# A change to a kernel

A Trainium2 kernel in Tile. Each change is traced through the code before it is run; then its result is given, and at the end why.

## The inputs

The reference program's inputs, by name, type and shape:

~~~text
x: float32 [16, 128, 1024]
ctx_4096: float32 [16, 128, 1024]
g_xattn: float32 [1]
g_ffn: float32 [1]
L0_xattn_Wq: float32 [1024, 1024]
L0_xattn_Wk: float32 [1024, 256]
L0_xattn_Wv: float32 [1024, 256]
L0_xattn_Wo: float32 [1024, 1024]
L0_ffn_W_gate: float32 [2752, 1024]
L0_ffn_W_up: float32 [2752, 1024]
L0_ffn_W_down: float32 [1024, 2752]
~~~

## The kernel

This version passes the check below.

~~~python
import math
from contextlib import ExitStack
import concourse.bass as bass
import concourse.tile as tile
from concourse import bass_isa, mybir
from concourse._compat import with_exitstack
from concourse.bass import ts
from concourse.masks import make_identity
F32 = mybir.dt.float32
F32R = mybir.dt.float32r
AF = mybir.ActivationFunctionType
ALU = mybir.AluOpType
PSUM = bass.MemoryType.PSUM
DRAM = bass.MemoryType.DRAM
P = 128
NTOK = 2048
D = 1024
KT = D // P
FF = 2752
NFT = 22
HALF = FF - 21 * P
KV = 8
G = 4
HD = 32
TB = 512
VW = 3 * HD
OW = 48
NBLK = NTOK // TB
BPB = TB // P
EPS = 1e-5
PACE = 1.0
EB = 1
SCALE = 1.0 / math.sqrt(HD)
CHUNKS = (range(0, 6), range(6, 12), range(12, 18), range(18, 22))
@with_exitstack
def flamingo_kernel(ctx: ExitStack, tc: tile.TileContext, x, ctxt, gx, gf, wqkv, wo, wgu, wd, out):
    nc = tc.nc
    def pool(name, side=None, space=None):
        kw = {"name": name, "bufs": 1}
        if side:
            kw["side"] = side
        if space:
            kw["space"] = space
        return tc.tile_pool(**kw)
    cst = ctx.enter_context(pool("cst", "left"))
    dr = ctx.enter_context(pool("dr", None, DRAM))
    psA = ctx.enter_context(pool("psA", None, PSUM))
    ap = ctx.enter_context(pool("ap", "left"))
    sh = ctx.enter_context(pool("sh", "right"))
    ident = cst.tile([P, P], F32, name="ident")
    make_identity(nc, ident)
    mhalf = cst.tile([P, 1], F32, name="mhalf")
    nc.gpsimd.memset(mhalf, -0.5)
    ones = cst.tile([P, 1], F32, name="ones")
    nc.gpsimd.memset(ones, 1.0)
    gate = cst.tile([P, 2], F32, name="gate")
    nc.sync.dma_start(gate[:, 0:1], gx.partition_broadcast(P))
    nc.sync.dma_start(gate[:, 1:2], gf.partition_broadcast(P))
    tg = cst.tile([P, 2], F32, name="tg")
    nc.scalar.activation(tg, gate, AF.Tanh)
    qd, kd, vd, od, x1d, xhd, xld = ([None] * NBLK for _ in range(7))
    for t in range(NBLK):
        qd[t] = dr.tile([KV // 2, 2, HD, 2 * G, TB], F32, name=f"qd{t}")
        kd[t] = dr.tile([2, HD, KV, TB], F32, name=f"kd{t}")
        od[t] = dr.tile([BPB, OW, G, KV // 2, 2 * P], F32, name=f"od{t}")
        vd[t] = dr.tile([TB, KV * VW], F32, name=f"vd{t}")
        x1d[t] = dr.tile([TB, D], F32, name=f"x1d{t}")
        xhd[t] = dr.tile([P, KT, TB], F32, name=f"xhd{t}")
        xld[t] = dr.tile([P, KT, TB], F32, name=f"xld{t}")
    def f32(a):
        return a.bitcast(F32)
    def split(h, l, src):
        nc.scalar.copy(h, src)
        nc.vector.tensor_tensor(l, src, f32(h), ALU.subtract)
    def mm3(ps, lh, ll, rh, rl, first, last):
        nc.tensor.matmul(ps, lh, rh, start=first, stop=False)
        nc.tensor.matmul(ps, lh, rl, start=False, stop=False)
        nc.tensor.matmul(ps, ll, rh, start=False, stop=last)
    def layernorm(sp, xt, xn, eng):
        st = sp.tile([P, 2, 6], F32, name="bst", tag="bst", bufs=2)
        for i in range(2):
            nc.vector.bn_stats(st[:, i, :], xt[:, ts(i, 512)])
        mv = sp.tile([P, 2], F32, name="mv", tag="mv", bufs=2)
        nc.vector.bn_aggr(mv, st)
        ve = sp.tile([P, 1], F32, name="ve", tag="ve", bufs=2)
        nc.vector.tensor_scalar(ve, mv[:, 1:2], EPS, None, ALU.add)
        rs = sp.tile([P, 1], F32, name="rs", tag="rs", bufs=2)
        nc.gpsimd.tensor_tensor(rs, ve, mhalf, ALU.pow)
        eng.tensor_scalar(xn, xt, mv[:, 0:1], rs, ALU.subtract, ALU.mult)
    def weight(sp, src, pre="w", n=D, bufs=2):
        raw = sp.tile([P, n], F32, name=pre + "raw", tag=pre + "raw", bufs=2)
        wh = sp.tile([P, n], F32R, name=pre + "h", tag=pre + "h", bufs=bufs)
        wl = sp.tile([P, n], F32R, name=pre + "l", tag=pre + "l", bufs=bufs)
        nc.scalar.dma_start(raw, src)
        split(wh, wl, raw)
        return wh, wl
    def project(pp, ps_, t):
        ch = sh.tile([P, KT, TB], F32R, name="ah", tag="ah")
        cl = sh.tile([P, KT, TB], F32R, name="al", tag="al")
        for k in range(KT):
            raw = pp.tile([P, TB], F32, name="craw", tag="craw", bufs=2)
            (nc.gpsimd if t else nc.scalar).dma_start(raw, ctxt[ts(k, P), ts(t, TB)])
            split(ch[:, k, :], cl[:, k, :], raw)
        qh = pp.tile([P, KT, TB], F32R, name="qh", tag="qh")
        ql = pp.tile([P, KT, TB], F32R, name="ql", tag="ql")
        xs = {}
        def normed(b):
            xs[b] = pp.tile([P, D], F32, name="xt", tag="xt", bufs=2)
            (nc.gpsimd if t else nc.scalar).dma_start(xs[b], x[ts(t * BPB + b, P), :])
            layernorm(pp, xs[b], xs[b], nc.vector)
        def transposed(b):
            for q in range(2):
                pt = ps_.tile([P, 4, P], F32, name="mm", tag="mm", bufs=3)
                for i in range(4):
                    nc.tensor.transpose(pt[:, i, :], xs[b][:, ts(4 * q + i, P)], ident)
                s = (slice(None), slice(4 * q, 4 * q + 4), ts(b, P))
                split(qh[s], ql[s], pt)
        def heads(w, ah, al, dst):
            wh, wl = w
            ps = ps_.tile([P, TB], F32, name="mm", tag="mm", bufs=3)
            for k in range(KT):
                mm3(ps, wh[:, ts(k, P)], wl[:, ts(k, P)], ah[:, k, :], al[:, k, :], k == 0, k == KT - 1)
            e = pp.tile([P, 2, TB], F32R, name="e", tag="e", bufs=EB)
            split(e[:, 0, :], e[:, 1, :], ps)
            nc.scalar.dma_start(dst.rearrange("s d h t -> (d h) s t"), f32(e))
        def values(b, wv):
            ps = ps_.tile([P, TB], F32, name="mm", tag="mm", bufs=3)
            for k in range(KT):
                wh, wl = wv[k // 4]
                s = ts(k % 4, 256)
                mm3(ps[:, :256], ch[:, k, ts(b, P)], cl[:, k, ts(b, P)], wh[:, s], wl[:, s], k == 0, k == KT - 1)
            vt = pp.tile([P, KV, VW], F32R, name="vt", tag="vt")
            pv = ps[:, :256].rearrange("p (h d) -> p h d", d=HD)
            split(vt[:, :, 2 * HD :], vt[:, :, :HD], pv)
            nc.gpsimd.tensor_copy(vt[:, :, HD : 2 * HD], ones.unsqueeze(2).to_broadcast([P, KV, HD]))
            nc.scalar.dma_start(vd[t][ts(b, P), :], f32(vt).rearrange("p h d -> p (h d)"))
        for f in range(2):
            w = weight(sh, wqkv[8 + f])
            if f == 0:
                normed(0)
                normed(1)
            heads(w, ch, cl, kd[t][:, ts(f, HD // 2)])
            transposed(f)
            normed(2 + f)
        wv = [weight(sh, wqkv[10 + i]) for i in range(2)]
        values(0, wv)
        values(1, wv)
        transposed(2)
        values(2, wv)
        transposed(3)
        values(3, wv)
        for f in range(8):
            heads(weight(sh, wqkv[f]), qh, ql, qd[t][f // 2, :, ts(f % 2, HD // 2)])
    def load_batch(t, b):
        bt = ts(b, P)
        ks = ap.tile([96, KV, P], F32R, name="ks", tag="ks")
        nc.sync.dma_start(f32(ks[:HD]), kd[t][0, :, :, bt])
        nc.sync.dma_start(f32(ks[HD:]), kd[t].rearrange("s d h t -> (s d) h t")[:, :, bt])
        vt = ap.tile([P, KV, VW], F32R, name="vta", tag="vta")
        nc.sync.dma_start(f32(vt).rearrange("p h d -> p (h d)"), vd[t][bt, :])
        return ks, vt
    def load_heads(t, b, c):
        qs = ap.tile([96, 2 * G, P], F32R, name="qs", tag="qs", bufs=2)
        src = qd[t][c, :, :, :, ts(b, P)]
        nc.sync.dma_start(f32(qs[: 2 * HD]), src.rearrange("s d h t -> (s d) h t"))
        nc.sync.dma_start(f32(qs[2 * HD :]), src[0])
        return qs
    def attend(t, extra=None):
        todo = [(b, c) for b in range(BPB) for c in range(KV // 2)]
        batches, heads = {}, {}
        def prefetch(n):
            if n < len(todo):
                b, c = todo[n]
                if c == 0:
                    batches[b] = load_batch(t, b)
                heads[n] = load_heads(t, b, c)
        def scores(n):
            prefetch(n + 1)
            b, c = todo[n]
            ks, _ = batches[b]
            qs = heads.pop(n)
            pt = ap.tile([P, 2, TB], F32, name="dt", tag="dt", bufs=3)
            for j in range(2):
                ps = psA.tile([P, TB], F32, name="sc", tag="sc")
                nc.tensor.matmul(ps, ks[:, 2 * c + j, :], qs[:, ts(j, G), :], start=True, stop=True)
                ss = pt[:, j, :]
                nc.scalar.copy(ss, ps)
                mx = ap.tile([P, TB], F32, name="mx", tag="mx", bufs=2)
                nc.gpsimd.partition_all_reduce(mx, ss, P, bass_isa.ReduceOp.max)
                nc.vector.tensor_tensor(ss, ss, mx, ALU.subtract)
            nc.scalar.activation(pt, pt, AF.Exp, scale=SCALE)
            return pt
        prefetch(0)
        yield
        probs = {0: scores(0)}
        for b2 in range(BPB // 2):
            oh = ap.tile([P, KV, 2, P], F32R, name="oh", tag="oh")
            ol = ap.tile([P, KV, 2, P], F32R, name="ol", tag="ol")
            for bi in range(2):
                b = 2 * b2 + bi
                for c in range(KV // 2):
                    n = 4 * b + c
                    if n + 1 < len(todo):
                        probs[n + 1] = scores(n + 1)
                    _, vt = batches[b]
                    pt = probs.pop(n)
                    os_ = ap.tile([OW, G, 2, P], F32, name="os", tag="os", bufs=2)
                    for j in range(2):
                        ph = ap.tile([P, TB], F32R, name="ph", tag="ph", bufs=2)
                        pl = ap.tile([P, TB], F32R, name="pl", tag="pl", bufs=2)
                        split(ph, pl, pt[:, j, :])
                        po = (extra if extra and j else psA).tile([P, TB], F32, name="av", tag="av")
                        h = 2 * c + j
                        nc.tensor.matmul(po[:VW], vt[:, h, :], ph, start=True, stop=False)
                        nc.tensor.matmul(po[:VW], vt[:, h, :], pl, start=False, stop=True)
                        oj = os_[:, :, j, :]
                        po = po.rearrange("p (g t) -> p g t", g=G)
                        nc.scalar.copy(oj, po[:OW])
                        nc.vector.tensor_tensor(oj[:HD], po[2 * HD : VW], oj[:HD], ALU.add)
                    nc.sync.dma_start(od[t][b, :, :, c, :], os_.rearrange("d g j t -> d g (j t)"))
                    yield
                oraw = ap.tile([P, KV, P], F32, name="oraw", tag="oraw", bufs=2)
                nc.sync.dma_start(oraw, od[t][b, :HD].rearrange("d g c (j t) -> (d g) (c j) t", j=2))
                rc = ap.tile([P, 32], F32, name="rc", tag="rc", bufs=2)
                nc.sync.dma_start(rc, od[t][b, HD].rearrange("g c (r x) -> (g c r) x", x=32))
                nc.vector.reciprocal(rc, rc)
                rd = dr.tile([G, KV * P], F32, name="rd", tag="rd", bufs=2)
                nc.sync.dma_start(rd.rearrange("g (r x) -> (g r) x", x=32), rc)
                rr = ap.tile([P, KV, P], F32, name="rr", tag="rr")
                for g in range(G):
                    nc.sync.dma_start(rr[g::G].rearrange("p h t -> p (h t)"), rd[g].partition_broadcast(HD))
                nc.vector.tensor_tensor(oraw, oraw, rr, ALU.mult)
                split(oh[:, :, bi, :], ol[:, :, bi, :], oraw)
            x1 = [ap.tile([P, D], F32, name="x1", tag="x1", bufs=2) for _ in range(2)]
            for bi in range(2):
                nc.scalar.dma_start(x1[bi], x[ts(t * BPB + 2 * b2 + bi, P), :])
            for dh in range(2):
                acc = [psA.tile([P, TB], F32, name="ao", tag="ao", bufs=2) for _ in range(2)]
                for kv in range(KV):
                    wh, wl = weight(ap, wo[kv, :, ts(dh, TB)], "wo", TB, 3)
                    for bi in range(2):
                        mm3(acc[bi], oh[:, kv, bi, :], ol[:, kv, bi, :], wh, wl, kv == 0, kv == KV - 1)
                    if kv % 2:
                        yield
                for bi in range(2):
                    s = x1[bi][:, ts(dh, TB)]
                    nc.vector.scalar_tensor_tensor(s, acc[bi], tg[:, 0:1], s, ALU.mult, ALU.add)
            for bi in range(2):
                b = 2 * b2 + bi
                nc.sync.dma_start(x1d[t][ts(b, P), :], x1[bi])
                xn = x1[bi]
                layernorm(ap, xn, xn, nc.vector)
                for q in range(2):
                    pt = psA.tile([P, 4, P], F32, name="ao", tag="ao", bufs=2)
                    for i in range(4):
                        nc.tensor.transpose(pt[:, i, :], xn[:, ts(4 * q + i, P)], ident)
                    eh = ap.tile([P, 4, P], F32R, name="woh", tag="woh", bufs=3)
                    el = ap.tile([P, 4, P], F32R, name="wol", tag="wol", bufs=3)
                    split(eh, el, pt)
                    nc.sync.dma_start(xhd[t][:, ts(q, 4), ts(b, P)], f32(eh))
                    nc.sync.dma_start(xld[t][:, ts(q, 4), ts(b, P)], f32(el))
                yield
    def arrive(tiles, t, ks):
        for dst, src in zip(tiles, (xhd, xld)):
            nc.gpsimd.dma_start(f32(dst[:, ks, :]), src[t][:, ks, :])
    def room():
        return [sh.tile([P, KT, TB], F32R, name=n, tag=n) for n in ("ah", "al")]
    def feed(fp, ps_, t, own, ahead):
        ah, al = own
        yr = fp.tile([P, BPB, D], F32, name="yr", tag="yr")
        def proj(unit):
            wh, wl = weight(sh, wgu[unit])
            ps = ps_.tile([P, TB], F32, name="mm", tag="mm", bufs=4)
            for k in range(KT):
                mm3(ps, wh[:, ts(k, P)], wl[:, ts(k, P)], ah[:, k, :], al[:, k, :], k == 0, k == KT - 1)
            return ps
        for ci, chunk in enumerate(CHUNKS):
            hs = {}
            for f in chunk:
                n = P if f < 21 else HALF
                sg = fp.tile([P, TB], F32, name="sg", tag="sg", bufs=2)
                hh = fp.tile([P, TB], F32R, name="hh", tag="hh", bufs=7)
                hl = fp.tile([P, TB], F32R, name="hl", tag="hl", bufs=7)
                pg = proj(2 * f)
                nc.scalar.activation(sg[:n], pg[:n], AF.Silu)
                if f < 21:
                    yield
                    pu = proj(2 * f + 1)
                    nc.vector.tensor_tensor(sg, pu, sg, ALU.mult)
                    split(hh, hl, sg)
                else:
                    up = fp.tile([P, TB], F32, name="up", tag="up")
                    nc.scalar.copy(up[:n], pg[n:])
                    nc.vector.tensor_tensor(sg[:n], up[:n], sg[:n], ALU.mult)
                    split(hh[:n], hl[:n], sg[:n])
                    nc.vector.tensor_copy(hh[n:], f32(hl[:n]))
                hs[f] = hh, hl
                yield
            fs = list(chunk)
            if ci == len(CHUNKS) - 1 and t + 1 < NBLK:
                yield True
                ahead.extend(room())
            for dh in range(2):
                acc = [ps_.tile([P, TB], F32, name="mm", tag="mm", bufs=4) for _ in range(BPB)]
                for u in range(0, len(fs), 2):
                    raw = sh.tile([P, D], F32, name="wraw", tag="wraw", bufs=2)
                    wh = sh.tile([P, D], F32R, name="wh", tag="wh", bufs=2)
                    wl = sh.tile([P, D], F32R, name="wl", tag="wl", bufs=2)
                    if fs[u + 1] < 21:
                        nc.scalar.dma_start(
                            raw.rearrange("p (u d) -> p u d", u=2),
                            wd[ts(fs[u] // 2, 2 * P), ts(dh, TB)].rearrange("(u p) d -> p u d", p=P),
                        )
                    else:
                        nc.scalar.dma_start(raw[:, :TB], wd[ts(fs[u], P), ts(dh, TB)])
                        for z in range(2):
                            nc.scalar.dma_start(raw[ts(z, HALF), TB:], wd[21 * P :, ts(dh, TB)])
                    split(wh, wl, raw)
                    if ci == 0 and u == 2:
                        nc.gpsimd.dma_start(
                            yr[:, :, ts(dh, TB)], x1d[t][:, ts(dh, TB)].rearrange("(b p) d -> p b d", p=P)
                        )
                    if ahead:
                        arrive(ahead, t + 1, ts(2 * dh + u // 2, 2))
                    for i in range(2):
                        f = fs[u + i]
                        hh, hl = hs[f]
                        first, last = u + i == 0, u + i == len(fs) - 1
                        s = ts(i, TB)
                        for b in range(BPB):
                            if f < 21:
                                mm3(acc[b], hh[:, ts(b, P)], hl[:, ts(b, P)], wh[:, s], wl[:, s], first, last)
                            else:
                                nc.tensor.matmul(acc[b], hh[:, ts(b, P)], wh[:, s], start=first, stop=False)
                                nc.tensor.matmul(acc[b], hh[:HALF, ts(b, P)], wl[:HALF, s], start=False, stop=last)
                    yield
                for b in range(BPB):
                    s = yr[:, b, ts(dh, TB)]
                    nc.vector.scalar_tensor_tensor(s, acc[b], tg[:, 1:2], s, ALU.mult, ALU.add)
                    if ci == len(CHUNKS) - 1:
                        nc.gpsimd.dma_start(out[ts(t * BPB + b, P), ts(dh, TB)], s)
    with pool("pp", "right") as pp, pool("ps0", None, PSUM) as ps0:
        project(pp, ps0, 0)
        for _ in attend(0, ps0):
            pass
        for t in range(1, NBLK):
            project(pp, ps0, t)
    with pool("fp", "right") as fp, pool("ps1", None, PSUM) as ps1:
        own = room()
        for k in range(KT // 2):
            arrive(own, 0, ts(k, 2))
        follow = attend(1)
        next(follow)
        for t in range(NBLK):
            ahead = []
            due = 0.0
            for done in feed(fp, ps1, t, own, ahead):
                if done:
                    for _ in follow:
                        pass
                    follow = attend(t + 2) if t + 2 < NBLK else iter(())
                    next(follow, None)
                    continue
                if ahead:
                    continue
                due += PACE
                while due >= 1:
                    next(follow, None)
                    due -= 1
            own = ahead
def kernel(**inputs):
    import numpy as np
    import concourse.bacc as bacc
    from concourse.bass_utils import run_bass_kernel_spmd as run
    c = np.ascontiguousarray
    w = {k[3:]: np.asarray(v) for k, v in inputs.items() if k.startswith("L0_")}
    def units(a):
        return c(a.reshape(KT, P, -1, P).transpose(2, 1, 0, 3).reshape(-1, P, D))
    def heads(a):
        return c(a.reshape(D, -1, 8, HD).transpose(0, 1, 3, 2).reshape(D, -1))
    g, u = w["ffn_W_gate"].T, w["ffn_W_up"].T
    n = 21 * P
    gu = np.empty((43, P, D), np.float32)
    gu[0:42:2] = units(c(g[:, :n]))
    gu[1:42:2] = units(c(u[:, :n]))
    gu[42:] = units(np.concatenate([g[:, n:], u[:, n:]], axis=1))
    wv = w["xattn_Wv"].reshape(2, 4, P, 256).transpose(0, 2, 1, 3).reshape(2, P, D)
    arrays = {
        "in_x": c(np.asarray(inputs["x"]).reshape(NTOK, D)),
        "in_ctxt": c(np.asarray(inputs["ctx_4096"]).reshape(NTOK, D).T),
        "in_gx": c(np.asarray(inputs["g_xattn"]).reshape(1)),
        "in_gf": c(np.asarray(inputs["g_ffn"]).reshape(1)),
        "in_wqkv": np.concatenate([units(heads(w["xattn_Wq"])), units(heads(w["xattn_Wk"])), wv]),
        "in_wo": c(w["xattn_Wo"].reshape(KV, G, HD, D).transpose(0, 2, 1, 3).reshape(KV, P, D)),
        "in_wgu": gu,
        "in_wd": c(w["ffn_W_down"].T),
    }
    nc = bacc.Bacc("TRN2", target_bir_lowering=False, num_devices=1)
    args = [nc.dram_tensor(k, a.shape, mybir.dt.from_np(a.dtype), kind="ExternalInput").ap() for k, a in arrays.items()]
    args.append(nc.dram_tensor("out_x", (NTOK, D), F32, kind="ExternalOutput").ap())
    with tile.TileContext(nc, schedule_with_timeline_sim=True) as tc:
        flamingo_kernel(tc, *args)
    r = run(nc, [arrays], core_ids=[0])
    return r.results[0]["out_x"].reshape(16, P, D)
~~~

## The check

Each version is built for the chip and then run in the instruction-level simulator with its race detector on. The run must end, and the outputs must be finite and agree with the reference within bounds. A version can fail by a data race, a semaphore race, a deadlock, NaN or inf, wrong values, a read of memory that it has not written, or a refusal by the build. The simulator fills memory that was never written with NaN and refuses most reads of bytes that still belong to an earlier tile. Tile gives a tile its slot at its first write; tiles of one tag take their slots in the order in which the code first writes them, while other ready work may be reordered; a deadlock over slots is found when the kernel is built.

## Change 1, to the kernel above

~~~diff
--- before.py
+++ after.py
@@ -28,8 +28,7 @@
 NBLK = NTOK // TB
 BPB = TB // P
 EPS = 1e-5
-PACE = 1.0
-EB = 1
+PACE = .7
 SCALE = 1.0 / math.sqrt(HD)
 CHUNKS = (range(0, 6), range(6, 12), range(12, 18), range(18, 22))
 @with_exitstack
@@ -58,15 +57,14 @@
     nc.sync.dma_start(gate[:, 1:2], gf.partition_broadcast(P))
     tg = cst.tile([P, 2], F32, name="tg")
     nc.scalar.activation(tg, gate, AF.Tanh)
-    qd, kd, vd, od, x1d, xhd, xld = ([None] * NBLK for _ in range(7))
+    qd, kd, vd, od, x1d, xd = ([None] * NBLK for _ in range(6))
     for t in range(NBLK):
         qd[t] = dr.tile([KV // 2, 2, HD, 2 * G, TB], F32, name=f"qd{t}")
         kd[t] = dr.tile([2, HD, KV, TB], F32, name=f"kd{t}")
         od[t] = dr.tile([BPB, OW, G, KV // 2, 2 * P], F32, name=f"od{t}")
         vd[t] = dr.tile([TB, KV * VW], F32, name=f"vd{t}")
         x1d[t] = dr.tile([TB, D], F32, name=f"x1d{t}")
-        xhd[t] = dr.tile([P, KT, TB], F32, name=f"xhd{t}")
-        xld[t] = dr.tile([P, KT, TB], F32, name=f"xld{t}")
+        xd[t] = dr.tile([P, 2, 2, KT // 2, TB], F32, name=f"xd{t}")
     def f32(a):
         return a.bitcast(F32)
     def split(h, l, src):
@@ -87,19 +85,25 @@
         rs = sp.tile([P, 1], F32, name="rs", tag="rs", bufs=2)
         nc.gpsimd.tensor_tensor(rs, ve, mhalf, ALU.pow)
         eng.tensor_scalar(xn, xt, mv[:, 0:1], rs, ALU.subtract, ALU.mult)
-    def weight(sp, src, pre="w", n=D, bufs=2):
-        raw = sp.tile([P, n], F32, name=pre + "raw", tag=pre + "raw", bufs=2)
-        wh = sp.tile([P, n], F32R, name=pre + "h", tag=pre + "h", bufs=bufs)
-        wl = sp.tile([P, n], F32R, name=pre + "l", tag=pre + "l", bufs=bufs)
-        nc.scalar.dma_start(raw, src)
+    def weight(src, q):
+        raw = sh.tile([P, D], F32, name="wraw", tag="wraw", bufs=2)
+        wh = sh.tile([P, D], F32R, name="wh", tag="wh", bufs=2)
+        wl = sh.tile([P, D], F32R, name="wl", tag="wl", bufs=2)
+        q.dma_start(raw, src)
         split(wh, wl, raw)
         return wh, wl
+    def outer(src):
+        raw = ap.tile([P, TB], F32, name="woraw", tag="woraw", bufs=2)
+        w = ap.tile([P, 2, TB], F32R, name="wo", tag="wo", bufs=3)
+        nc.scalar.dma_start(raw, src)
+        split(w[:, 0], w[:, 1], raw)
+        return w[:, 0], w[:, 1]
     def project(pp, ps_, t):
         ch = sh.tile([P, KT, TB], F32R, name="ah", tag="ah")
         cl = sh.tile([P, KT, TB], F32R, name="al", tag="al")
         for k in range(KT):
             raw = pp.tile([P, TB], F32, name="craw", tag="craw", bufs=2)
-            (nc.gpsimd if t else nc.scalar).dma_start(raw, ctxt[ts(k, P), ts(t, TB)])
+            (nc.sync if t else nc.scalar).dma_start(raw, ctxt[ts(k, P), ts(t, TB)])
             split(ch[:, k, :], cl[:, k, :], raw)
         qh = pp.tile([P, KT, TB], F32R, name="qh", tag="qh")
         ql = pp.tile([P, KT, TB], F32R, name="ql", tag="ql")
@@ -120,7 +124,7 @@
             ps = ps_.tile([P, TB], F32, name="mm", tag="mm", bufs=3)
             for k in range(KT):
                 mm3(ps, wh[:, ts(k, P)], wl[:, ts(k, P)], ah[:, k, :], al[:, k, :], k == 0, k == KT - 1)
-            e = pp.tile([P, 2, TB], F32R, name="e", tag="e", bufs=EB)
+            e = pp.tile([P, 2, TB], F32R, name="e", tag="e", bufs=2)
             split(e[:, 0, :], e[:, 1, :], ps)
             nc.scalar.dma_start(dst.rearrange("s d h t -> (d h) s t"), f32(e))
         def values(b, wv):
@@ -133,16 +137,16 @@
             pv = ps[:, :256].rearrange("p (h d) -> p h d", d=HD)
             split(vt[:, :, 2 * HD :], vt[:, :, :HD], pv)
             nc.gpsimd.tensor_copy(vt[:, :, HD : 2 * HD], ones.unsqueeze(2).to_broadcast([P, KV, HD]))
-            nc.scalar.dma_start(vd[t][ts(b, P), :], f32(vt).rearrange("p h d -> p (h d)"))
+            nc.sync.dma_start(vd[t][ts(b, P), :], f32(vt).rearrange("p h d -> p (h d)"))
         for f in range(2):
-            w = weight(sh, wqkv[8 + f])
+            w = weight(wqkv[8 + f], nc.scalar)
             if f == 0:
                 normed(0)
                 normed(1)
             heads(w, ch, cl, kd[t][:, ts(f, HD // 2)])
             transposed(f)
             normed(2 + f)
-        wv = [weight(sh, wqkv[10 + i]) for i in range(2)]
+        wv = [weight(wqkv[10 + i], nc.scalar) for i in range(2)]
         values(0, wv)
         values(1, wv)
         transposed(2)
@@ -150,14 +154,14 @@
         transposed(3)
         values(3, wv)
         for f in range(8):
-            heads(weight(sh, wqkv[f]), qh, ql, qd[t][f // 2, :, ts(f % 2, HD // 2)])
+            heads(weight(wqkv[f], nc.scalar), qh, ql, qd[t][f // 2, :, ts(f % 2, HD // 2)])
     def load_batch(t, b):
         bt = ts(b, P)
         ks = ap.tile([96, KV, P], F32R, name="ks", tag="ks")
-        nc.sync.dma_start(f32(ks[:HD]), kd[t][0, :, :, bt])
-        nc.sync.dma_start(f32(ks[HD:]), kd[t].rearrange("s d h t -> (s d) h t")[:, :, bt])
+        nc.scalar.dma_start(f32(ks[:HD]), kd[t][0, :, :, bt])
+        nc.scalar.dma_start(f32(ks[HD:]), kd[t].rearrange("s d h t -> (s d) h t")[:, :, bt])
         vt = ap.tile([P, KV, VW], F32R, name="vta", tag="vta")
-        nc.sync.dma_start(f32(vt).rearrange("p h d -> p (h d)"), vd[t][bt, :])
+        nc.scalar.dma_start(f32(vt).rearrange("p h d -> p (h d)"), vd[t][bt, :])
         return ks, vt
     def load_heads(t, b, c):
         qs = ap.tile([96, 2 * G, P], F32R, name="qs", tag="qs", bufs=2)
@@ -194,8 +198,8 @@
         yield
         probs = {0: scores(0)}
         for b2 in range(BPB // 2):
-            oh = ap.tile([P, KV, 2, P], F32R, name="oh", tag="oh")
-            ol = ap.tile([P, KV, 2, P], F32R, name="ol", tag="ol")
+            oh = ap.tile([P, 2, KV, P], F32R, name="oh", tag="oh")
+            ol = ap.tile([P, 2, KV, P], F32R, name="ol", tag="ol")
             for bi in range(2):
                 b = 2 * b2 + bi
                 for c in range(KV // 2):
@@ -219,8 +223,8 @@
                         nc.vector.tensor_tensor(oj[:HD], po[2 * HD : VW], oj[:HD], ALU.add)
                     nc.sync.dma_start(od[t][b, :, :, c, :], os_.rearrange("d g j t -> d g (j t)"))
                     yield
-                oraw = ap.tile([P, KV, P], F32, name="oraw", tag="oraw", bufs=2)
-                nc.sync.dma_start(oraw, od[t][b, :HD].rearrange("d g c (j t) -> (d g) (c j) t", j=2))
+                oraw = ap.tile([P, KV, P], F32, name="oraw", tag="oraw")
+                nc.scalar.dma_start(oraw, od[t][b, :HD].rearrange("d g c (j t) -> (d g) (c j) t", j=2))
                 rc = ap.tile([P, 32], F32, name="rc", tag="rc", bufs=2)
                 nc.sync.dma_start(rc, od[t][b, HD].rearrange("g c (r x) -> (g c r) x", x=32))
                 nc.vector.reciprocal(rc, rc)
@@ -230,16 +234,16 @@
                 for g in range(G):
                     nc.sync.dma_start(rr[g::G].rearrange("p h t -> p (h t)"), rd[g].partition_broadcast(HD))
                 nc.vector.tensor_tensor(oraw, oraw, rr, ALU.mult)
-                split(oh[:, :, bi, :], ol[:, :, bi, :], oraw)
+                split(oh[:, bi], ol[:, bi], oraw)
             x1 = [ap.tile([P, D], F32, name="x1", tag="x1", bufs=2) for _ in range(2)]
             for bi in range(2):
                 nc.scalar.dma_start(x1[bi], x[ts(t * BPB + 2 * b2 + bi, P), :])
             for dh in range(2):
                 acc = [psA.tile([P, TB], F32, name="ao", tag="ao", bufs=2) for _ in range(2)]
                 for kv in range(KV):
-                    wh, wl = weight(ap, wo[kv, :, ts(dh, TB)], "wo", TB, 3)
+                    wh, wl = outer(wo[kv, :, ts(dh, TB)])
                     for bi in range(2):
-                        mm3(acc[bi], oh[:, kv, bi, :], ol[:, kv, bi, :], wh, wl, kv == 0, kv == KV - 1)
+                        mm3(acc[bi], oh[:, bi, kv, :], ol[:, bi, kv, :], wh, wl, kv == 0, kv == KV - 1)
                     if kv % 2:
                         yield
                 for bi in range(2):
@@ -254,22 +258,24 @@
                     pt = psA.tile([P, 4, P], F32, name="ao", tag="ao", bufs=2)
                     for i in range(4):
                         nc.tensor.transpose(pt[:, i, :], xn[:, ts(4 * q + i, P)], ident)
-                    eh = ap.tile([P, 4, P], F32R, name="woh", tag="woh", bufs=3)
-                    el = ap.tile([P, 4, P], F32R, name="wol", tag="wol", bufs=3)
-                    split(eh, el, pt)
-                    nc.sync.dma_start(xhd[t][:, ts(q, 4), ts(b, P)], f32(eh))
-                    nc.sync.dma_start(xld[t][:, ts(q, 4), ts(b, P)], f32(el))
+                    e = ap.tile([P, 2, 4, P], F32R, name="wo", tag="wo", bufs=3)
+                    split(e[:, 0], e[:, 1], pt)
+                    nc.sync.dma_start(
+                        xd[t][:, q, :, :, ts(b, P)].rearrange("p s k t -> p (s k) t"),
+                        f32(e).rearrange("p s k t -> p (s k) t"),
+                    )
                 yield
-    def arrive(tiles, t, ks):
-        for dst, src in zip(tiles, (xhd, xld)):
-            nc.gpsimd.dma_start(f32(dst[:, ks, :]), src[t][:, ks, :])
+    def arrive(tiles, t, n):
+        cols = ts(n // 2, TB // 2)
+        for i, dst in enumerate(tiles):
+            nc.gpsimd.dma_start(f32(dst[:, ts(n % 2, KT // 2), cols]), xd[t][:, n % 2, i, :, cols])
     def room():
         return [sh.tile([P, KT, TB], F32R, name=n, tag=n) for n in ("ah", "al")]
     def feed(fp, ps_, t, own, ahead):
         ah, al = own
         yr = fp.tile([P, BPB, D], F32, name="yr", tag="yr")
         def proj(unit):
-            wh, wl = weight(sh, wgu[unit])
+            wh, wl = weight(wgu[unit], nc.sync)
             ps = ps_.tile([P, TB], F32, name="mm", tag="mm", bufs=4)
             for k in range(KT):
                 mm3(ps, wh[:, ts(k, P)], wl[:, ts(k, P)], ah[:, k, :], al[:, k, :], k == 0, k == KT - 1)
@@ -278,9 +284,9 @@
             hs = {}
             for f in chunk:
                 n = P if f < 21 else HALF
-                sg = fp.tile([P, TB], F32, name="sg", tag="sg", bufs=2)
                 hh = fp.tile([P, TB], F32R, name="hh", tag="hh", bufs=7)
                 hl = fp.tile([P, TB], F32R, name="hl", tag="hl", bufs=7)
+                sg = fp.tile([P, TB], F32, name="sg", tag="sg", bufs=2)
                 pg = proj(2 * f)
                 nc.scalar.activation(sg[:n], pg[:n], AF.Silu)
                 if f < 21:
@@ -307,21 +313,21 @@
                     wh = sh.tile([P, D], F32R, name="wh", tag="wh", bufs=2)
                     wl = sh.tile([P, D], F32R, name="wl", tag="wl", bufs=2)
                     if fs[u + 1] < 21:
-                        nc.scalar.dma_start(
+                        nc.sync.dma_start(
                             raw.rearrange("p (u d) -> p u d", u=2),
                             wd[ts(fs[u] // 2, 2 * P), ts(dh, TB)].rearrange("(u p) d -> p u d", p=P),
                         )
                     else:
-                        nc.scalar.dma_start(raw[:, :TB], wd[ts(fs[u], P), ts(dh, TB)])
+                        nc.sync.dma_start(raw[:, :TB], wd[ts(fs[u], P), ts(dh, TB)])
                         for z in range(2):
-                            nc.scalar.dma_start(raw[ts(z, HALF), TB:], wd[21 * P :, ts(dh, TB)])
+                            nc.sync.dma_start(raw[ts(z, HALF), TB:], wd[21 * P :, ts(dh, TB)])
                     split(wh, wl, raw)
                     if ci == 0 and u == 2:
-                        nc.gpsimd.dma_start(
+                        nc.scalar.dma_start(
                             yr[:, :, ts(dh, TB)], x1d[t][:, ts(dh, TB)].rearrange("(b p) d -> p b d", p=P)
                         )
                     if ahead:
-                        arrive(ahead, t + 1, ts(2 * dh + u // 2, 2))
+                        arrive(ahead, t + 1, 2 * dh + u // 2)
                     for i in range(2):
                         f = fs[u + i]
                         hh, hl = hs[f]
@@ -348,7 +354,7 @@
     with pool("fp", "right") as fp, pool("ps1", None, PSUM) as ps1:
         own = room()
         for k in range(KT // 2):
-            arrive(own, 0, ts(k, 2))
+            arrive(own, 0, k)
         follow = attend(1)
         next(follow)
         for t in range(NBLK):
~~~

### Trace

1. Hunks in order.
 - `PACE` 1.0 to .7; `EB` removed.
 - DRAM tiles `xhd`, `xld` become `xd[t]` of `[P, 2, 2, KT // 2, TB]`.
 - `weight` is fixed to pool `sh` and takes a queue; new `outer` in `ap` uses tags `woraw` (2) and `wo` (3, `[P, 2, TB]`).
 - `project`: `craw` on sync for t>0; `e` gets 2 slots; the `vd` store goes to sync.
 - `load_batch` moves from sync to scalar.
 - `oh`/`ol` become `[P, 2, KV, P]`; `oraw` drops to one slot and loads on scalar.
 - The end of `attend` writes one `e` (tag `wo`) to `xd` in one DMA.
 - `arrive` takes an index n.
 - `feed`: weights on sync, `yr` on scalar, the `sg` tile() line moved.

2. Names. The calls are `weight(wqkv[8 + f], nc.scalar)`, `weight(wqkv[10 + i], nc.scalar)`, `weight(wqkv[f], nc.scalar)`, `weight(wgu[unit], nc.sync)` and `outer(wo[kv, :, ts(dh, TB)])`. Each matches its new signature. `EB` was used only in `heads`, which now says `bufs=2`. `xhd`/`xld` were used only in `attend` and `arrive`, both rewritten. Inside `outer` the local is `w` and the source is a parameter, so `wo` is not shadowed.

3. Does SBUF still fit? Bytes per partition.
 - `ap`: ks 4096, vta 3072, qs 8192, dt 12288, mx 4096, oh+ol 16384, os 8192, ph+pl 8192, oraw 4096, rc 256, rr 4096, x1 8192, woraw 4096, wo 12288, statistics about 320. Total about 97856.
 - `sh`: 32768 + 3×8192 = 57344.
 - `pp`: craw 4096, qh+ql 32768, xt 8192, e 8192, vt 3072, statistics about 320. Total about 56640.
 - `cst`: about 700.

 The sum is about 212540 against about 208 KiB, which is close. The movement settles it: `oraw` gives back 4096, the second `e` takes 4096, and `woh`+`wol` (6×2048) equals `wo` (3×4096). The peak equals that of the passing version to the byte. In the second phase `fp` is 16384+4096+14336+14336+2048 = 51200, below `pp`. PSUM is untouched: sc 1, av 1, ao 2, plus mm 3 + av 1 or mm 4, which is 8 banks.

4. Layout of `xd`. The write for (b, q) takes `xd[t][:, q, :, :, ts(b, P)]`, shape [128, 2, 4, 128], with strides 2048 for s and 512 for k. Since 4×512 = 2048, `(s k)` merges to [128, 8, 128]. The source `f32(e)` is dense and merges to the same shape. s=0 is the high part and s=1 the low, by `split(e[:, 0], e[:, 1], pt)`. Dim 0 is the partition and the last dim is contiguous, so the SBUF side respects the partition rule.

5. `arrive`. n=0 is q 0, columns 0..255; n=1 is q 1, columns 0..255; n=2 is q 0, columns 256..511; n=3 is q 1, columns 256..511. The destination is `dst[:, ts(n % 2, KT // 2), cols]`, [128, 4, 256], and the source `xd[t][:, n % 2, i, :, cols]` has the same shape. Block q*4+k agrees with the transposes `ts(4 * q + i, P)`, and i=0 fills `ah`. In the prologue `range(KT // 2)` gives 0..3. In `feed`, the last chunk has fs=[18..21], so u is 0 or 2, dh 0 or 1, and `2 * dh + u // 2` gives 0,1,2,3. Every byte of `ah`/`al` is written once.

6. Is `xd[t+1]` written before it is read, with the slower pace? At `yield True` the driver runs `for _ in follow: pass`, draining `attend(t + 1)` before `ahead.extend(room())`. With .7, fewer pieces run earlier, but all writes of `xd[t+1]` and `x1d[t+1]` still precede their reads in code. For t=0, `attend(0)` ran in full. Tile then orders the DRAM accesses across queues with waits. Closed by the drain loop.

7. `outer` and tag `wo`. Each trip writes `w[:, 0]`, then `w[:, 1]`, then six matmuls read both. Each slice is a dense [128, 512]. Later `e` takes the same tag with the same 1024 elements per partition and is freed by its DMA. Three slots, at most one tile needed at a time by any instruction: trip 3 waits for trip 0's matmuls, which are earlier in code. No cycle.

8. `oh[:, bi]` is [P, KV, P], equal to `oraw`; the matmuls read `oh[:, bi, kv, :]`, dense [128, 128]. Writer and readers use the same index order.

9. `oraw` with one slot. For b=1 the load waits for b=0's multiply and split. Those need `rr`, hence `rd`, hence `rc`, all from od[t][0], and `oh`, which is written for both bi. None of these depends on b=1. For b=2 the split needs a new `oh`, released by the `outer` matmuls of b2=0, earlier in code. `oraw` for b=2 needs only the split of b=1. No cycle.

10. `load_batch` on the scalar queue is the sharpest point. `ks` and `vta` have one slot. At n=3, `scores(3)` first calls `prefetch(4)`, which writes a new `ks` and `vta`; then `scores(3)` reads the old `ks`, and the values for n=2 and n=3 read the old `vt`. So these loads wait on work later in code. Can ACT stand behind them for ever? The `ks` load needs the `scores(3)` matmuls, whose single `sc` bank is emptied by `nc.scalar.copy(ss, ps)` on ACT. The `vta` load needs the n=3 matmuls, fed by `split` on ACT. In strict code order ACT would block itself.

11. Does the build keep code order there? A tile gets its slot at its first write, and tiles of one tag take their slots in code order; other ready work may go first. The `ks` load is not placed until a slot is free, so the ACT copies of `scores(3)` go ahead. The old sync order had the same shape: the `vta` load stood before `load_heads(4)` on one queue, `scores(4)` needs that `qs`, and the n=3 matmuls that free `vta` follow `scores(4)` in PE code order. Without reordering that would have been circular too.

12. Cycle test without queue order: new `ks` ← `scores(3)` matmuls ← qs(3) and old ks. New `vta` ← n=3 matmuls ← pt(3) (`dt` has 3 slots) and os slot of n=1 ← its store. `scores(4)` needs new `ks` only, not new `vta`. No edge returns to the new loads, so a legal order exists, and the scheduler's order also fixes the ACT order.

13. Remaining queues. `craw`, `vd` and weights on sync, and `yr` on scalar, are plain float32 copies with no cast, as a hardware queue requires; the Trainium skill's DMA page ties only casts and accumulates to GpSimd. `vd` written on sync and read on scalar needs a completion wait, which Tile generates. Moving the `sg` tile() line changes nothing, because first writes stay sg, hh, hl. `e` with two slots only loosens.

14. Weighing. Shapes, indices, space and write-before-read close. The riskiest new access is the `ks`/`vta` load on the ACT queue, ahead of ACT work that frees its slot; the slot-at-first-write rule with reordering, and the acyclic chain of step 12, close it. A build-time slot deadlock is the remaining risk. The forecast is a pass.

Verdict before the run: it passes the check (chance of passing: 87 in 100).

### Result

The version passed the check.

## Why change 1 passed

A near version was refused by the build:

~~~text
ValueError: only gpsimd can initiate dmas that cast (dtypes that differ, or float32r to float32r), but attempted to cast in_=AP(tensor=DRamTensorHandle(name='in_wqkv', shape=VecI64([12, 128, 1024]), dtype=dt.float32r, base_partition=0, manual_sbuf_range=None, manual_base_name=None, donated_from=None), offset=1048576, ap=[[1024, 128], [1, 1024]], const_val=None, runtime_checks=(), dep_tracking_offset=None) to out=AP(tensor=Tile(name='wl_142', shape=VecI64([128, 1024]), dtype=dt.float32r, base_partition=0, manual_sbuf_range=None, manual_base_name=None, donated_from=None), offset=0, ap=[[1024, 128], [1, 1024]], const_val=None, runtime_checks=(), dep_tracking_offset=None)
[cut]
~~~

From that version to this one (the hunks that bear on the fault; 16 others are left out):

~~~diff
--- before.py
+++ after.py
@@ -87,14 +86,16 @@
         nc.gpsimd.tensor_tensor(rs, ve, mhalf, ALU.pow)
         eng.tensor_scalar(xn, xt, mv[:, 0:1], rs, ALU.subtract, ALU.mult)
-    def weight(src):
-        wh = sh.tile([P, D], F32R, name="wh", tag="wh", bufs=4)
-        wl = sh.tile([P, D], F32R, name="wl", tag="wl", bufs=4)
-        nc.scalar.dma_start(wl, src.bitcast(F32R))
-        split(wh, wl)
+    def weight(src, q):
+        raw = sh.tile([P, D], F32, name="wraw", tag="wraw", bufs=2)
+        wh = sh.tile([P, D], F32R, name="wh", tag="wh", bufs=2)
+        wl = sh.tile([P, D], F32R, name="wl", tag="wl", bufs=2)
+        q.dma_start(raw, src)
+        split(wh, wl, raw)
         return wh, wl
     def outer(src):
-        w = ap.tile([P, 2, TB], F32R, name="wo", tag="wo", bufs=4)
-        nc.scalar.dma_start(f32(w[:, 1]), src)
-        split(w[:, 0], w[:, 1])
+        raw = ap.tile([P, TB], F32, name="woraw", tag="woraw", bufs=2)
+        w = ap.tile([P, 2, TB], F32R, name="wo", tag="wo", bufs=3)
+        nc.scalar.dma_start(raw, src)
+        split(w[:, 0], w[:, 1], raw)
         return w[:, 0], w[:, 1]
     def project(pp, ps_, t):
~~~

The rule that decides the near version is in its message, and the Trainium skill's DMA page says the same: a DMA into a float32r destination counts as a cast, even from a float32r source, and only GpSimd's software queue may cast.

The near version's `weight` issued `nc.scalar.dma_start(wl, src.bitcast(F32R))`. The message names exactly this pair: `in_wqkv` at offset 1048576, which is 8 × 128 × 1024, so `wqkv[8]`, the first call of `weight`, into a `wl` tile. Viewing the source as float32r made the two dtypes equal in name, but the message counts "float32r to float32r" as a cast too.

This version loads `raw`, an F32 tile, with `q.dma_start(raw, src)` from an F32 tensor, then rounds on ACT and VectorE in `split(wh, wl, raw)`. So the queue may be `nc.scalar` or `nc.sync`. Other loads into F32R tiles stay legal through `f32(...)`, for instance the moved `nc.scalar.dma_start(f32(ks[:HD]), ...)`.

The place most exposed to a deadlock is that same `load_batch`, now on ACT's queue ahead of copies that free its one-slot tags. The check's slot rule lets other ready work go first, and the dependences of the `ks` and `vta` loads contain no cycle. The pass shows that the build found an order.

On a chip. No chip run of this version is shown, and a pass in the simulator leaves that open.

The trace in hindsight. Steps 10 to 12 carried the forecast: the one-slot `ks` and `vta` loads on ACT's queue have no circular dependence. Steps 11 and 12 lean on the scheduler reordering ready work, as the check states; the emitted order is not printed. The pass settles that the slots, the tight space sum of step 3 and the new `xd` indices hold in the build and simulator. Step 13 states the cast rule for `craw`, `vd`, the weights and `yr`, but does not test the moved loads into the float32r tiles `ks` and `vta`; the `f32(...)` views there close that.

To carry over. When a DMA is moved to SP's or ACT's queue, or a staging tile is dropped, check the dtype under which each destination is addressed: float32r counts as a cast even from float32r, and only GpSimd's software queue may cast.
